# Peeling the first trip of the normalisation, layer and group loops on ACT, PE and DVE, and leaving out constant waits for zero

A Trainium2 kernel in raw Bass, reviewed for correctness before it was run.

## The reference

~~~python
import numpy as np
import jax
import jax.numpy as jnp
def _softmax(x, axis=-1):
    return jax.nn.softmax(x, axis=axis)
def _gelu(x):
    return jax.nn.gelu(x, approximate=True)
def _silu(x):
    return jax.nn.silu(x)
def _sigmoid(x):
    return jax.nn.sigmoid(x)
def _layernorm(x, axis=-1, eps=1e-05):
    m = jnp.mean(x, axis=axis, keepdims=True)
    v = jnp.var(x, axis=axis, keepdims=True)
    return (x - m) / jnp.sqrt(v + eps)
def _scatter_add(tgt, idx, src, axis=0):
    return tgt.at[idx].add(src)
def _segment_sum(src, seg, n):
    return jax.ops.segment_sum(src, seg, n)
kernel_name = 'mk_gnn_ffn_d1_gnn_r8_897ada'
def setup_inputs(seed: int=0):
    np.random.seed(seed)
    _w = jnp.asarray
    def _rec_inputs():
        import jax
        import jax.numpy as jnp
        _gk = jax.random.key(seed)
        x = -0.0003713 + 1 * jax.random.normal(jax.random.fold_in(_gk, 1), (6250, 256), jnp.float32)
        _s = jax.random.randint(jax.random.fold_in(_gk, 2), (50000,), 0, 6250, jnp.int32)
        _d = jax.random.randint(jax.random.fold_in(_gk, 3), (50000,), 0, 6250, jnp.int32)
        _loop = jnp.arange(6250, dtype=jnp.int32)
        src = jnp.concatenate([_s, _d, _loop])
        dst = jnp.concatenate([_d, _s, _loop])
        _o = jnp.argsort(dst, stable=True)
        src = src[_o]
        dst = dst[_o]
        return (x, src, dst)
    x, src, dst = _rec_inputs()
    def _L0_gnn_setup():
        import jax, jax.numpy as jnp
        import numpy as np
        N_NODES, N_EDGES, D_IN, D_HID, N_LAYERS = (6250, 100000, 256, 256, 3)
        key = jax.random.key(seed)
        k_x, k_e, k_w = jax.random.split(key, 3)
        x = jax.random.normal(k_x, (N_NODES, D_IN), dtype=jnp.float32)
        edge_index = jax.random.randint(k_e, (2, N_EDGES), 0, N_NODES, dtype=jnp.int32)
        W = jax.random.normal(k_w, (N_LAYERS, D_IN, D_HID), dtype=jnp.float32) * (1.0 / np.sqrt(D_IN))
        b = jnp.zeros((N_LAYERS, D_HID), dtype=jnp.float32)
        return {'x': x, 'edge_index': edge_index, 'W': W, 'b': b}
    _L0_gnn_all = _L0_gnn_setup()
    _L0_gnn_in = {k: v for k, v in _L0_gnn_all.items() if k in ('W', 'b')}
    del _L0_gnn_all
    def _L0_ffn_setup():
        import jax, jax.numpy as jnp
        import numpy as np
        B, T, D, H, E = (16, 512, 256, 512, 8)
        key = jax.random.key(seed)
        ks = jax.random.split(key, 5)
        x = jax.random.normal(ks[0], (B, T, D), dtype=jnp.float32)
        gate_w = jax.random.normal(ks[1], (D, E), dtype=jnp.float32) * 0.02
        gate_b = jnp.zeros((E,), dtype=jnp.float32)
        W1 = jax.random.normal(ks[2], (E, D, H), dtype=jnp.float32) * 0.02
        b1 = jnp.zeros((E, H), dtype=jnp.float32)
        W2 = jax.random.normal(ks[3], (E, H, D), dtype=jnp.float32) * 0.02
        b2 = jnp.zeros((E, D), dtype=jnp.float32)
        return {'x': x, 'gate_w': gate_w, 'gate_b': gate_b, 'W1': W1, 'b1': b1, 'W2': W2, 'b2': b2}
    _L0_ffn_all = _L0_ffn_setup()
    _L0_ffn_in = {k: v for k, v in _L0_ffn_all.items() if k in ('gate_w', 'gate_b', 'W1', 'b1', 'W2', 'b2')}
    del _L0_ffn_all
    return {'x': x, 'src': src, 'dst': dst, 'L0_gnn_W': _L0_gnn_in['W'], 'L0_gnn_b': _L0_gnn_in['b'], 'L0_ffn_gate_w': _L0_ffn_in['gate_w'], 'L0_ffn_gate_b': _L0_ffn_in['gate_b'], 'L0_ffn_W1': _L0_ffn_in['W1'], 'L0_ffn_b1': _L0_ffn_in['b1'], 'L0_ffn_W2': _L0_ffn_in['W2'], 'L0_ffn_b2': _L0_ffn_in['b2']}
def reference(x, src, dst, L0_gnn_W, L0_gnn_b, L0_ffn_gate_w, L0_ffn_gate_b, L0_ffn_W1, L0_ffn_b1, L0_ffn_W2, L0_ffn_b2):
    import jax
    import jax.numpy as jnp
    def _L0_gnn_ref(x, edge_index, W, b):
        import jax, jax.numpy as jnp
        import numpy as np
        N_NODES, N_EDGES, D_IN, D_HID, N_LAYERS = (6250, 100000, 256, 256, 3)
        N = x.shape[0]
        loops = jnp.arange(N, dtype=edge_index.dtype)
        src = jnp.concatenate([edge_index[0], loops])
        dst = jnp.concatenate([edge_index[1], loops])
        deg = jax.ops.segment_sum(jnp.ones(dst.shape, jnp.float32), dst, num_segments=N)
        dinv = jnp.where(deg > 0, jax.lax.rsqrt(deg), 0.0)
        norm = (dinv[src] * dinv[dst])[:, None]
        h = x
        for l in range(W.shape[0]):
            t = h @ W[l]
            msg = t[src] * norm
            agg = jax.ops.segment_sum(msg, dst, num_segments=N)
            h = jax.nn.relu(agg + b[l])
        return h
    def _L0_ffn_ref(x, gate_w, gate_b, W1, b1, W2, b2):
        import jax, jax.numpy as jnp
        import numpy as np
        B, T, D, H, E = (16, 512, 256, 512, 8)
        Bb, Tt, Dd = x.shape
        Ee = gate_w.shape[1]
        xf = x.reshape(-1, Dd)
        N = xf.shape[0]
        logits = xf @ gate_w + gate_b
        probs = jax.nn.softmax(logits, axis=-1)
        top2_vals, top2_idx = jax.lax.top_k(probs, 2)
        cw = jnp.zeros((N, Ee), dtype=xf.dtype).at[jnp.arange(N)[:, None], top2_idx].add(top2_vals)
        def step(acc, params):
            w1, bb1, w2, bb2, we = params
            h = jax.nn.gelu(xf @ w1 + bb1, approximate=False)
            y = h @ w2 + bb2
            return (acc + we[:, None] * y, None)
        out, _ = jax.lax.scan(step, jnp.zeros_like(xf), (W1, b1, W2, b2, cw.T))
        return out.reshape(Bb, Tt, Dd)
    edge_index = jnp.stack([src, dst])
    x = x + _L0_gnn_ref(_layernorm(x, axis=-1), edge_index, L0_gnn_W, L0_gnn_b)
    x = x + _L0_ffn_ref(_layernorm(x, axis=-1)[None], L0_ffn_gate_w, L0_ffn_gate_b, L0_ffn_W1, L0_ffn_b1, L0_ffn_W2, L0_ffn_b2)[0]
    return x
_drawn_inputs = setup_inputs
def setup_inputs(seed=0):
    import zlib
    import numpy as np
    out = dict(_drawn_inputs(seed))
    spreads = {'L0_gnn_b': (0.0, 0.1),
     'L0_ffn_gate_b': (0.0, 0.424),
     'L0_ffn_b1': (0.0, 0.8),
     'L0_ffn_b2': (0.0, 0.313)}
    factors = {'L0_ffn_W1': 2.851, 'L0_ffn_W2': 2.679}
    for name, (base, spread) in spreads.items():
        noise = np.random.default_rng([zlib.crc32(name.encode()), seed]).standard_normal(out[name].shape)
        drawn = base * np.exp(spread * noise) if base else spread * noise
        out[name] = jnp.asarray(drawn.astype(out[name].dtype))
    for name, factor in factors.items():
        out[name] = (out[name] * factor).astype(out[name].dtype)
    return out
~~~

## The kernel before

This version passed the check below.

Parts that the change does not touch are left out, as marked.

~~~python
from contextlib import ExitStack
import concourse.bass as bass
from concourse import mybir
F32, BF16, I32, U32 = mybir.dt.float32, mybir.dt.bfloat16, mybir.dt.int32, mybir.dt.uint32
ALU = mybir.AluOpType
ACT = mybir.ActivationFunctionType
AX_X = mybir.AxisListType.X
P = 128
TN = 125
FAR = 16383.0
LN_EPS = 1e-5
RING = 40
MATS = 16
HALF = RING // 2
LEAD = 8
GT = 5
SPLITS = ((0, 3), (3, 2))
NCHUNK = 6
def expert_plan(n_exp, n_hid):
    ups = [[("up", e, m, s) for m in range(n_hid) for s in range(len(SPLITS))] for e in range(n_exp)]
    downs = [[("down", e, i) for i in range(GT)] for e in range(n_exp)]
    plan = list(ups[0])
    for e in range(n_exp):
        a, b = (ups[e + 1] if e + 1 < n_exp else []), downs[e]
        n = max(len(a), len(b))
        for j in range(n):
            plan += a[j * len(a) // n:(j + 1) * len(a) // n] + b[j * len(b) // n:(j + 1) * len(b) // n]
    cost = [TN * SPLITS[u[3]][1] * 2 if u[0] == "up" else 256 * n_hid for u in plan]
    total, at, done, pieces = sum(cost), 0, 0, []
    for c in range(GT * NCHUNK):
        piece = []
        while at < len(plan) and done + cost[at] / 2 < total * (c + 1) / (GT * NCHUNK):
            piece.append(plan[at])
# ... lines 34 to 38 left out
def build(nc, x, src, dst, gnn_W, gnn_b, gate_w, gate_b, W1, b1, W2, b2, out):
    N, D = x.shape
    E = src.shape[0]
    L = gnn_W.shape[0]
    NE, _, H = W1.shape
    KD, KH = D // P, H // P
    NT = N // TN
    NG = NT // GT
    CHUNKS = -(-E // P)
    ROWS = CHUNKS + 1
    STEPS = CHUNKS + NT - 1
    SG = -(-STEPS // P)
    CG = -(-ROWS // P)
    SC = SG * P
    assert STEPS % MATS == 0 and LEAD < MATS
    assert N == NT * TN and NT == NG * GT and NG % 2 == 0 and STEPS % RING == 0 and D == 256
    assert STEPS + LEAD <= SC + P and NT <= P and E < 2 ** 24
    D3 = 3 * D
    ROUNDS = STEPS // RING
    PIECES = expert_plan(NE, KH)
    UP_N, DOWN_N = NE * KH * len(SPLITS), NE * GT
    with ExitStack() as ctx:
        def sb(name, shape, dt):
            return ctx.enter_context(nc.sbuf_tensor(name, shape, dt))
        def sem(name):
            return ctx.enter_context(nc.semaphore(name))
        src_rows = nc.dram_tensor("src_rows", (ROWS, P), I32, kind="Internal").ap()
        dst_rows = nc.dram_tensor("dst_rows", (ROWS, P), I32, kind="Internal").ap()
        table = [nc.dram_tensor(f"table{l}", (N, D3), BF16, kind="Internal").ap() for l in range(L)]
# ... lines 68 to 145 left out
        bank = [ctx.enter_context(nc.psum_tensor(f"bank{i}", [P, 512], F32)) for i in range(8)]
# ... lines 147 to 157 left out
        expert_w = sem("expert_w")
        passed = sem("passed")
        dve_seq = sem("dve_seq")
        act_seq = sem("act_seq")
# ... lines 162 to 177 left out
        lo_g = sem("lo_g")
        table0_out = [sem("table0_out0"), sem("table0_out1")]
        slot_in = [sem(f"slot_in{i}") for i in range(RING)]
        idx_ready = sem("idx_ready")
# ... lines 182 to 186 left out
        agg_done = sem("agg_done")
        agg_copied = sem("agg_copied")
        aggT_ps = sem("aggT_ps")
        aggT_copied = sem("aggT_copied")
        node_done = sem("node_done")
        pre_done = sem("pre_done")
        hid_done = sem("hid_done")
        hi_done = sem("hi_done")
        lo_done = sem("lo_done")
        rest_done = sem("rest_done")
        parts_out = [sem("parts_out0"), sem("parts_out1")]
        xn_done = sem("xn_done")
        xT_ps = sem("xT_ps")
        xT_copied = sem("xT_copied")
        gate_ps = sem("gate_ps")
# ... lines 202 to 205 left out
        cwT_copied = sem("cwT_copied")
        b2_ps = sem("b2_ps")
        acc_ready = sem("acc_ready")
        up_done = sem("up_done")
        gelu_done = sem("gelu_done")
        down_done = sem("down_done")
        added = sem("added")
        out_written = [sem("out_written0"), sem("out_written1")]
        x_t = x.rearrange("(t p) c -> p t c", p=TN)
        out_t = out.rearrange("(g t p) c -> p g t c", p=TN, t=GT)
# ... lines 216 to 219 left out
        def _(sp):
# ... lines 221 to 235 left out
            sp.dma_start(dst_c[0:ROWS - whole * P, whole, :], dst_rows[whole * P:ROWS, :]).then_inc(chunks_in, 16)
            with sp.Fori(0, L * ROUNDS) as i:
                for k in range(RING):
                    sp.wait_ge(slot_in[k], i * 16 + 16)
                    sp.sem_inc(landed, 1)
            for b in range(2):
                sp.wait_ge(out_written[b], 16 * NG // 2)
        @block.gpsimd
        def _(pool):
            nc.gpsimd.memset(pad_row[:, 0, :], int(FAR))
            nc.gpsimd.memset(pad_row[:, 1, :], 0).then_inc(pads, 1)
            nc.gpsimd.iota(iota_i[:, :], pattern=[[1, P]], base=0, channel_multiplier=0).then_inc(consts, 1)
            nc.gpsimd.iota(part_i[:, :], pattern=[[P, SG]], base=0, channel_multiplier=1).then_inc(consts, 1)
            nc.gpsimd.memset(dst_c[:, CG - 1, :], int(FAR)).then_inc(consts, 1)
            nc.gpsimd.memset(ones[:, :], 1.0).then_inc(consts, 1)
            nc.gpsimd.memset(ident[:, :], 0.0).then_inc(consts, 1)
# ... lines 252 to 267 left out
            for l in range(L):
                for b in range(2):
                    if l == 0:
                        pool.wait_ge(table0_out[b], 16 * (NG // 2))
                    else:
                        pool.wait_ge(parts_out[b], 16 * (NT // 2) * l)
                with pool.Fori(0, ROUNDS) as i:
                    for h in range(2):
                        pool.wait_ge(step_used, i * RING + (STEPS * (l + 1) + MATS + h * HALF - HALF))
                        nc.gpsimd.tensor_copy(idx_now[:, h * HALF:(h + 1) * HALF],
                                              src_step[:, bass.ds(i * RING + h * HALF, HALF)]).then_inc(idx_ready, 1)
                        pool.wait_ge(idx_ready, i * 2 + (2 * ROUNDS * l + h + 1))
                        pool.sem_inc(passed, 1)
                        for k in range(h * HALF, (h + 1) * HALF):
                            nc.gpsimd.indirect_dma_start(
# ... lines 283 to 285 left out
        def _(act):
            act.sem_inc(agg_copied, 1)
            for i in range(5):
                n = NT // 5
# ... lines 290 to 294 left out
            act.dma_start(b2_sb[:, :], b2).then_inc(small_w, 16)
            act.dma_start(b1_row[:, :], b1.rearrange("e (m p) -> (e m) p", p=P)).then_inc(small_w, 16)
            seq = [0]
            def link(ins):
                seq[0] += 1
                ins.then_inc(act_seq, 1)
                act.wait_ge(act_seq, seq[0])
            act.wait_ge(ends_ps, 1)
            for k in range(2):
                for half in range(2):
                    n = min(512, CG * P - half * 512)
                    link(nc.scalar.activation(ends_row[0:NT, k, half * 512:half * 512 + n],
                                              bank[2 * k + half][0:NT, 0:n], ACT.Copy))
            act.wait_ge(scales_ready, 1)
            with act.Fori(0, NG // 2) as i:
                for b in range(2):
                    for t in range(GT):
                        tile = i * (2 * GT) + (b * GT + t)
                        ins = nc.scalar.activation(x_all[:, bass.ds(tile, 1), :], x_all[:, bass.ds(tile, 1), :],
                                                   ACT.Identity, bias=ln_s[:, 5, bass.ds(tile, 1)],
                                                   scale=ln_s[:, 4, bass.ds(tile, 1)])
                    ins.then_inc(normed, 1)
                    act.wait_ge(normed, i * 2 + (b + 1))
                    act.wait_ge(table0_out[b], i * 16)
                    act.sem_inc(passed, 1)
                    nc.scalar.activation(parts_g[:, b, :, 0:D], x_all[:, bass.ds(i * (2 * GT) + b * GT, GT), :],
                                         ACT.Copy).then_inc(hi_g, 1)
                    act.wait_ge(lo_g, i * 2 + (b + 1))
                    act.dma_start(table[0].rearrange("(t p) c -> p t c", p=TN)[:, bass.ds(i * (2 * GT) + b * GT, GT), :],
                                  parts_g[:, b, :, :]).then_inc(table0_out[b], 16)
            for b in range(2):
                act.wait_ge(table0_out[b], 16 * (NG // 2))
            act.dma_start(w1_sb, W1.rearrange("e (k p) h -> p e k h", p=P)).then_inc(expert_w, 16)
            act.dma_start(w2_sb, W2.rearrange("e (m p) c -> p e m c", p=P)).then_inc(expert_w, 16)
            def load_own(l, t, b):
                act.dma_start(own[:, b, :], table_t[l][bass.ds(t, 1), :, :].rearrange("o p c -> (o p) c")
                              ).then_inc(own_in[b], 16)
            def load_x(t, b):
                act.dma_start(x_in[:, b, :], x_rows[bass.ds(t, 1), :, :].rearrange("o p c -> (o p) c")
                              ).then_inc(x_in_in[b], 16)
            def copy_agg(n, b):
                act.wait_ge(agg_done, n + 1)
                act.wait_ge(aggT_ps, n)
                nc.scalar.activation(agg[:, :], agg_ps[b][:, 0:D], ACT.Copy).then_inc(agg_copied, 1)
            def copy_aggT(n):
                act.wait_ge(aggT_ps, n + 1)
                act.wait_ge(node_done, n)
                nc.scalar.activation(aggT[:, :, :], small_ps[:, 0:KD * P].rearrange("p (k n) -> p k n", k=KD),
                                     ACT.Copy).then_inc(aggT_copied, 1)
            def tile_body(l, n, t, b, more):
                copy_agg(n, b)
                if more:
                    load_own(l, t + 2, b)
                copy_aggT(n)
                act.wait_ge(pre_done, n + 1)
                act.wait_ge(rest_done, n)
                nc.scalar.activation(hid[:, :], pre[:, :], ACT.Relu, scale=dinv[:, bass.ds(t, 1)]).then_inc(hid_done, 1)
                act.wait_ge(hid_done, n + 1)
                act.wait_ge(parts_out[b], (n - b) * 8)
                nc.scalar.activation(parts[:, b, 0:D], hid[0:TN, :], ACT.Copy).then_inc(hi_done, 1)
                act.wait_ge(lo_done, n + 1)
                act.dma_start(table_t[l + 1][bass.ds(t, 1), :, :].rearrange("o p c -> (o p) c"),
                              parts[:, b, :]).then_inc(parts_out[b], 16)
            for l in range(L - 1):
                if l:
                    for b in range(2):
                        act.wait_ge(parts_out[b], 16 * (NT // 2) * l)
                for b in range(2):
                    load_own(l, b, b)
                with act.Fori(0, NT // 2 - 1) as i:
                    for b in range(2):
                        tile_body(l, i * 2 + (NT * l + b), i * 2 + b, b, True)
                for b in range(2):
                    tile_body(l, NT * l + NT - 2 + b, NT - 2 + b, b, False)
            l = L - 1
            for b in range(2):
                act.wait_ge(parts_out[b], 16 * (NT // 2) * l)
            for b in range(2):
                load_own(l, b, b)
                load_x(b, b)
            def experts(gf, bf, pieces):
                for piece in pieces:
                    for u in piece:
                        if u[0] == "up":
                            _, e, m, s = u
                            no = e * KH * len(SPLITS) + m * len(SPLITS) + s
                            t0, tn = SPLITS[s]
                            act.wait_ge(up_done, gf * UP_N + (no + 1))
                            if m == 0 and s == 0:
                                act.wait_ge(down_done, gf * DOWN_N + GT * e)
                            nc.scalar.activation(hT[:, e % 2, m, t0 * TN:(t0 + tn) * TN], up_ps[no % 2][:, 0:tn * TN],
                                                 ACT.Gelu, bias=b1_sb[:, e, m:m + 1]).then_inc(gelu_done, 1)
            def group(g0, b, with_tiles, with_experts):
                for k in range(GT):
                    t = g0 * GT + k
                    n = t + NT * l
                    tb = (b * GT + k) % 2
                    pc = PIECES[k * NCHUNK:(k + 1) * NCHUNK] if with_experts else [[]] * NCHUNK
                    ex = (g0 - 1, 1 - b)
                    if with_tiles:
                        copy_agg(n, tb)
                        if with_tiles != "last" or k < GT - 2:
                            load_own(l, t + 2, tb)
                    experts(*ex, pc[0:1])
# ... lines 399 to 401 left out
                    if with_tiles:
                        if with_tiles != "last" or k < GT - 2:
                            act.wait_ge(acc_ready, 2 * t + 1)
                            load_x(t + 2, tb)
                    experts(*ex, pc[2:3])
                    if with_tiles:
                        act.wait_ge(xT_ps, t + 1)
                        nc.scalar.activation(xT[:, b, :, k * TN:(k + 1) * TN],
                                             small_ps[:, 0:KD * TN].rearrange("p (k n) -> p k n", k=KD),
                                             ACT.Copy).then_inc(xT_copied, 1)
                    experts(*ex, pc[3:4])
                    if with_tiles:
                        act.wait_ge(logits_done, t + 1)
                        nc.scalar.activation(gate[:, 1, :], gate[:, 0, :], ACT.Exp, bias=st[:, 12:13],
                                             accum_out=st[:, 13:14]).then_inc(exp_done, 1)
                    experts(*ex, pc[4:5])
                    if with_tiles:
                        act.wait_ge(cwT_ps, t + 1)
                        act.wait_ge(b2_ps, t)
                        nc.scalar.activation(cwT[:, :], small_ps[0:NE, 0:TN], ACT.Copy).then_inc(cwT_copied, 1)
                    experts(*ex, pc[5:6])
                if with_experts:
                    act.wait_ge(added, (g0 - 1) * DOWN_N + (DOWN_N + 2))
                    dst_ap = out_t[:, bass.ds(g0 - 1, 1), :, :].rearrange("p o t c -> p (o t) c")
                    act.dma_start(dst_ap, acc[:, 1 - b, :, :]).then_inc(out_written[1 - b], 16)
            group(0, 0, "first", False)
            with act.Fori(0, (NG - 2) // 2) as i:
                group(i * 2 + 1, 1, "mid", True)
                group(i * 2 + 2, 0, "mid", True)
            group(NG - 1, 1, "last", True)
            group(NG, 0, None, True)
        @block.tensor
        def _(pe):
            pe.sem_inc(down_done, GT)
            pe.wait_ge(consts, 9)
            pe.wait_ge(diag_ready, 2 * CG)
            for k in range(2):
                for g in range(CG):
                    ins = nc.tensor.matmul(bank[2 * k + g // 4][0:NT, (g % 4) * P:(g % 4 + 1) * P], ones[:, 0:NT],
                                           diag[:, k, g, :], start=True, stop=True)
            ins.then_inc(ends_ps, 1)
            pe.wait_ge(wide_ready, 1)
            nc.tensor.matmul(bank[4][:, 0:NT], wide[:, 0, :], tri[:, :], start=True, stop=True)
            nc.tensor.matmul(bank[5][:, 0:NT], wide[:, 1, :], ident[0:NT, 0:NT], start=True,
                             stop=True).then_inc(first_ps, 1)
            pe.wait_ge(small_w, 96)
            nc.tensor.transpose(bank[6][:, 0:NE * KH], b1_row[:, :], ident[0:NE * KH, 0:NE * KH]).then_inc(b1_turned, 1)
# ... lines 449 to 457 left out
                return lo, hi
            pe.wait_ge(steps_ready, 3)
            nc.tensor.matmul(bank[7][:, 0:NT], ident_b[:, :], ident_b[:, 0:NT], start=True, stop=False)
            with pe.Fori(0, NT) as t:
                lo, hi = bounds_of(t)
                with pe.Fori(lo, hi) as s:
                    pe.wait_ge(edge_m_ready, s + 1)
                    nc.tensor.matmul(bank[7][:, 0:NT], edge_m[:, bass.ds((s % MATS) * P, P)],
                                     one_at[:, bass.ds(t * -1 + (NT - 1), NT)], start=False,
                                     stop=False).then_inc(step_used, 1)
            nc.tensor.matmul(bank[7][:, 0:NT], ident_b[:, :], ident_b[:, 0:NT], start=False,
                             stop=True).then_inc(deg_done, 1)
            def aggregate(l, n, t, b):
                pe.wait_ge(own_in[b], (n - b) * 8 + 16)
                pe.wait_ge(agg_copied, n)
                ps = agg_ps[b][:, 0:D]
                nc.tensor.matmul(ps, ident_b[0:TN, :], own[:, b, 0:D], start=True, stop=False)
                nc.tensor.matmul(ps, ident_b[0:TN, :], own[:, b, D:2 * D], start=False, stop=False)
                lo, hi = bounds_of(t)
                with pe.Fori(lo, hi) as s:
                    pe.wait_ge(edge_m_ready, s + (STEPS * (l + 1) + 1))
                    pe.wait_ge(landed, s + (STEPS * l + 1))
                    slot = s % RING
                    for j in range(3):
                        ins = nc.tensor.matmul(ps, edge_m[:, bass.ds((s % MATS) * P, P)],
                                               msg[:, bass.ds(slot * D3 + j * D, D)], start=False, stop=False)
                    ins.then_inc(step_used, 1)
                nc.tensor.matmul(ps, ident_b[0:TN, :], own[:, b, 2 * D:3 * D], start=False,
                                 stop=True).then_inc(agg_done, 1)
            def turn_agg(n):
                pe.wait_ge(agg_copied, n + 2)
                for k in range(KD):
                    ins = nc.tensor.transpose(small_ps[:, k * P:(k + 1) * P], agg[:, k * P:(k + 1) * P], ident[:, :])
                ins.then_inc(aggT_ps, 1)
            def weigh(l, n):
                pe.wait_ge(aggT_copied, n + 1)
                pe.wait_ge(pre_done, n)
                for k in range(KD):
                    ins = nc.tensor.matmul(node_ps[:, 0:D], aggT[:, k, :], w_sb[:, l, k, :], start=(k == 0),
                                           stop=(k == KD - 1))
                ins.then_inc(node_done, 1)
            pe.wait_ge(small_w, 96)
            pe.wait_ge(scales_ready, 1)
            for l in range(L - 1):
                with pe.Fori(0, NT // 2) as i:
                    for b in range(2):
                        t = i * 2 + b
                        n = i * 2 + (NT * l + b)
                        aggregate(l, n, t, b)
                        turn_agg(n)
                        weigh(l, n)
            l = L - 1
            pe.wait_ge(expert_w, 32)
            def experts(gf, bf, pieces):
                for piece in pieces:
                    for u in piece:
                        if u[0] == "up":
                            _, e, m, s = u
                            no = e * KH * len(SPLITS) + m * len(SPLITS) + s
                            t0, tn = SPLITS[s]
                            pe.wait_ge(gelu_done, gf * UP_N + (no + 1))
                            for k in range(KD):
                                ins = nc.tensor.matmul(up_ps[no % 2][:, 0:tn * TN], w1_sb[:, e, k, m * P:(m + 1) * P],
                                                       xT[:, bf, k, t0 * TN:(t0 + tn) * TN], start=(k == 0),
                                                       stop=(k == KD - 1))
                            ins.then_inc(up_done, 1)
                        else:
                            _, e, i = u
                            no = e * GT + i
                            pe.wait_ge(gelu_done, gf * UP_N + ((e + 1) * KH * len(SPLITS) + 2))
                            pe.wait_ge(added, gf * DOWN_N + (no + 1))
                            for m in range(KH):
                                ins = nc.tensor.matmul(down_ps[no % 2][0:TN, 0:D], hT[:, e % 2, m, i * TN:(i + 1) * TN],
                                                       w2_sb[:, e, m, :], start=(m == 0), stop=(m == KH - 1))
                            ins.then_inc(down_done, 1)
            def group(g0, b, with_tiles, with_experts):
                for k in range(GT):
                    t = g0 * GT + k
                    n = t + NT * l
                    pc = PIECES[k * NCHUNK:(k + 1) * NCHUNK] if with_experts else [[]] * NCHUNK
                    ex = (g0 - 1, 1 - b)
                    if with_tiles:
                        aggregate_last(n, t, (b * GT + k) % 2)
                    if with_experts and k == 0:
                        pe.wait_ge(xT_copied, g0 * GT)
                    experts(*ex, pc[0:1])
                    if with_tiles:
                        turn_agg(n)
                    experts(*ex, pc[1:2])
                    if with_tiles:
                        pe.wait_ge(acc_ready, 2 * t)
                        weigh(l, n)
                    experts(*ex, pc[2:3])
                    if with_tiles:
                        pe.wait_ge(xn_done, t + 1)
                        for c in range(KD):
                            ins = nc.tensor.transpose(small_ps[:, c * TN:(c + 1) * TN], xn[:, c * P:(c + 1) * P],
                                                      ident[0:TN, 0:TN])
                        ins.then_inc(xT_ps, 1)
                    experts(*ex, pc[3:4])
                    if with_tiles:
                        pe.wait_ge(xT_copied, t + 1)
                        for c in range(KD):
                            ins = nc.tensor.matmul(small_ps[0:TN, 0:NE], xT[:, b, c, k * TN:(k + 1) * TN],
                                                   gw_sb[:, c, :], start=(c == 0), stop=(c == KD - 1))
                        ins.then_inc(gate_ps, 1)
                    experts(*ex, pc[4:5])
                    if with_tiles:
                        pe.wait_ge(cw_done, t + 1)
                        nc.tensor.transpose(small_ps[0:NE, 0:TN], cw[:, b, k, :],
                                            ident[0:TN, 0:TN]).then_inc(cwT_ps, 1)
                    experts(*ex, pc[5:6])
                    if with_tiles:
                        pe.wait_ge(cwT_copied, t + 1)
                        nc.tensor.matmul(node_ps[0:TN, 0:D], cwT[:, :], b2_sb[:, :], start=True,
                                         stop=True).then_inc(b2_ps, 1)
            def aggregate_last(n, t, b):
                aggregate(l, n, t, b)
            group(0, 0, "first", False)
            with pe.Fori(0, (NG - 2) // 2) as i:
                group(i * 2 + 1, 1, "mid", True)
                group(i * 2 + 2, 0, "mid", True)
            group(NG - 1, 1, "last", True)
            group(NG, 0, None, True)
        @block.vector
        def _(dve):
            dve.sem_inc(step_used, MATS)
            dve.sem_inc(gelu_done, 2)
            dve.sem_inc(added, 2)
            base, at = [0], [0]
            def link(ins):
                at[0] += 1
                ins.then_inc(dve_seq, 1)
                dve.wait_ge(dve_seq, base[0] + at[0])
            V = nc.vector
            def link_alone(ins):
                link(ins)
                dve.sem_inc(passed, 1)
            def rsqrt(y, v, tmp):
                link(V.tensor_scalar(y.bitcast(I32), v.bitcast(I32), 1, None, ALU.logical_shift_right))
# ... lines 598 to 645 left out
            for i in range(5):
                dve.wait_ge(x_loaded[i], 16)
            with dve.Fori(0, NT // 5) as i:
                for j in range(5):
                    ins = V.bn_stats(stats[:, bass.ds(i * 5 + j, 1), :].rearrange("p o s -> p (o s)"),
# ... lines 651 to 679 left out
            def edge_matrices(l, t):
                lo = dve.value_load(bounds[0:1, 1, bass.ds(t, 1)], min_val=0, max_val=STEPS - 1)
                hi = dve.value_load(bounds[0:1, 1, bass.ds(t + 1, 1)], min_val=1, max_val=STEPS)
                with dve.Fori(lo, hi) as s:
                    edge_matrix(l, s)
            with dve.Fori(0, STEPS // 8) as i:
                for k in range(8):
                    edge_matrix(-1, i * 8 + k)
# ... lines 688 to 694 left out
                                   op0=ALU.mult, op1=ALU.mult).then_inc(scales_ready, 1)
            start = at[0]
            with dve.Fori(0, NG // 2) as i:
                for b in range(2):
                    part = x_all[:, bass.ds(i * (2 * GT) + b * GT, GT), :]
                    dve.wait_ge(hi_g, i * 2 + (b + 1))
                    base[0], at[0] = start + i * 4, 2 * b
                    link_alone(V.tensor_tensor(part, part, parts_g[:, b, :, 0:D], ALU.subtract))
                    link(V.tensor_copy(parts_g[:, b, :, D:2 * D], part))
                    V.tensor_tensor(parts_g[:, b, :, 2 * D:3 * D], part, parts_g[:, b, :, D:2 * D],
                                    ALU.subtract).then_inc(lo_g, 1)
            start += 4 * (NG // 2)
            def before(l, n, t):
                dve.wait_ge(node_done, n + 1)
                dve.wait_ge(hid_done, n)
                V.scalar_tensor_tensor(out=pre[:, :], in0=node_ps[:, 0:D], scalar=dinv[:, bass.ds(t, 1)],
                                       in1=bias_sb[:, l, :], op0=ALU.mult, op1=ALU.add).then_inc(pre_done, 1)
            for l in range(L - 1):
                with dve.Fori(0, NT // 2) as i:
                    for b in range(2):
                        n = i * 2 + (NT * l + b)
                        edge_matrices(l, i * 2 + b)
                        before(l, n, i * 2 + b)
                        dve.wait_ge(hi_done, n + 1)
                        V.tensor_tensor(rest[0:TN, :], hid[0:TN, :], parts[:, b, 0:D], ALU.subtract).then_inc(rest_done, 1)
                        dve.wait_ge(rest_done, n + 1)
                        base[0], at[0] = start + i * 2, b
                        link(V.tensor_copy(parts[:, b, D:2 * D], rest[0:TN, :]))
                        V.tensor_tensor(parts[:, b, 2 * D:3 * D], rest[0:TN, :], parts[:, b, D:2 * D],
                                        ALU.subtract).then_inc(lo_done, 1)
                start += NT
            l = L - 1
            def experts(gf, bf, pieces):
                for piece in pieces:
                    for u in piece:
                        if u[0] == "down":
                            _, e, i = u
                            no = e * GT + i
                            dve.wait_ge(down_done, gf * DOWN_N + (no + 1 + GT))
                            if e:
                                dve.wait_ge(added, gf * DOWN_N + (no - GT + 1 + 2))
                            V.scalar_tensor_tensor(out=acc[:, bf, i, :], in0=down_ps[no % 2][0:TN, 0:D],
                                                   scalar=cw[:, bf, i, e:e + 1], in1=acc[:, bf, i, :],
                                                   op0=ALU.mult, op1=ALU.add).then_inc(added, 1)
            LINKS = 25
            def group(g0, b, with_tiles, with_experts):
                for k in range(GT):
                    t = g0 * GT + k
                    n = t + NT * l
                    tb = (b * GT + k) % 2
                    pc = PIECES[k * NCHUNK:(k + 1) * NCHUNK] if with_experts else [[]] * NCHUNK
                    ex = (g0 - 1, 1 - b)
                    base[0], at[0] = t * LINKS + start, 0
                    x2 = acc[:, b, k, :]
                    if with_tiles:
                        edge_matrices(l, t)
                    experts(*ex, pc[0:2])
                    if with_tiles:
                        dve.wait_ge(node_done, n + 1)
                        V.scalar_tensor_tensor(out=pre[:, :], in0=node_ps[:, 0:D], scalar=dinv[:, bass.ds(t, 1)],
                                               in1=bias_sb[:, l, :], op0=ALU.mult, op1=ALU.add).then_inc(pre_done, 1)
                        dve.wait_ge(pre_done, n + 1)
                        dve.wait_ge(x_in_in[tb], (t - tb) * 8 + 16)
                        if k == 0:
                            dve.wait_ge(out_written[b], (g0 - b) * 8)
                        V.scalar_tensor_tensor(out=x2, in0=pre[0:TN, :], scalar=0.0, in1=x_in[:, tb, :],
                                               op0=ALU.max, op1=ALU.add).then_inc(acc_ready, 1)
                        dve.wait_ge(acc_ready, 2 * t + 1)
                        link_alone(V.bn_stats(st[:, 0:6], x2))
                        link(V.bn_aggr(st[:, 6:8], st[:, 0:6]))
                        link(V.tensor_scalar(st[:, 7:8], st[:, 7:8], LN_EPS, None, ALU.add))
                        rsqrt(st[:, 8:9], st[:, 7:8], st[:, 15:16])
                        dve.wait_ge(xT_ps, t)
                        V.tensor_scalar(xn[:, :], x2, st[:, 6:7], st[:, 8:9], ALU.subtract, ALU.mult).then_inc(xn_done, 1)
                    experts(*ex, pc[2:4])
                    if with_tiles:
                        dve.wait_ge(gate_ps, t + 1)
                        link(V.tensor_tensor(gate[:, 0, :], small_ps[0:TN, 0:NE], gb_sb[0:TN, :], ALU.add))
                        link(V.tensor_reduce(st[:, 9:10], gate[:, 0, :], AX_X, ALU.max))
                        V.tensor_scalar(st[:, 12:13], st[:, 9:10], -1.0, None, ALU.mult).then_inc(logits_done, 1)
                        dve.wait_ge(exp_done, t + 1)
                        link(V.reciprocal(st[:, 14:15], st[:, 13:14]))
                        link_alone(V.tensor_scalar(gate[:, 2, :], gate[:, 1, :], st[:, 14:15], None, ALU.mult))
                        link_alone(V.max(gate[:, 3, :], gate[:, 2, :]))
                        link(V.max_index(top_i[:, :], gate[:, 3, :], gate[:, 2, :]))
                        link(V.tensor_copy(st[:, 10:12], top_i[:, 0:2]))
                        link(V.tensor_scalar(gate[:, 4, :], iota_f[0:TN, 0:NE], st[:, 10:11], gate[:, 3, 0:1],
                                             ALU.is_equal, ALU.mult))
                        link(V.tensor_scalar(gate[:, 5, :], iota_f[0:TN, 0:NE], st[:, 11:12], gate[:, 3, 1:2],
                                             ALU.is_equal, ALU.mult))
                        V.tensor_tensor(cw[:, b, k, :], gate[:, 4, :], gate[:, 5, :], ALU.add).then_inc(cw_done, 1)
                        while at[0] < LINKS:
                            link(V.memset(st[:, 15:16], 0.0))
                    experts(*ex, pc[4:6])
                    if with_tiles:
                        dve.wait_ge(b2_ps, t + 1)
                        V.tensor_tensor(x2, node_ps[0:TN, 0:D], x2, ALU.add).then_inc(acc_ready, 1)
                        if k == GT - 1:
                            dve.wait_ge(acc_ready, 2 * t + 2)
            group(0, 0, "first", False)
            with dve.Fori(0, (NG - 2) // 2) as i:
                group(i * 2 + 1, 1, "mid", True)
                group(i * 2 + 2, 0, "mid", True)
            group(NG - 1, 1, "last", True)
            group(NG, 0, None, True)
_INS = ['x', 'src', 'dst', 'L0_gnn_W', 'L0_gnn_b', 'L0_ffn_gate_w', 'L0_ffn_gate_b', 'L0_ffn_W1', 'L0_ffn_b1',
        'L0_ffn_W2', 'L0_ffn_b2']
def kernel(**inputs):
    import numpy as _np
    import concourse.bacc as _bacc
    from concourse import mybir as _mybir
    from concourse.bass_utils import run_bass_kernel_spmd as _run
    nc = _bacc.Bacc("TRN2", target_bir_lowering=False, num_devices=1)
    arrays, args = {}, []
    for name in _INS:
        a = _np.ascontiguousarray(inputs[name])
        arrays[f"in_{name}_dram"] = a
        args.append(nc.dram_tensor(f"in_{name}_dram", a.shape, _mybir.dt.from_np(a.dtype), kind="ExternalInput").ap())
    args.append(nc.dram_tensor("out_0_dram", inputs['x'].shape, _mybir.dt.float32, kind="ExternalOutput").ap())
# ... lines 814 to 817 left out
~~~

## The change

Several waits compare a semaphore with a value that is zero on the first trip of a loop, where there is no earlier user of the buffer to wait for. The change runs those first trips as straight-line code with Python integers. A helper, `wait`, emits nothing when the value is a constant that is not positive. The remaining loops start at 1, and the group loop is shifted by one so that groups 0, 1, 8, 9 and 10 are unrolled and groups 2 to 7 stay in the loop.

~~~diff
--- before.py
+++ after.py
@@ -15,8 +15,11 @@
 LEAD = 8
 GT = 5
 SPLITS = ((0, 3), (3, 2))
 NCHUNK = 6
+def wait(eng, sem, value):
+    if not isinstance(value, int) or value > 0:
+        eng.wait_ge(sem, value)
 def expert_plan(n_exp, n_hid):
     ups = [[("up", e, m, s) for m in range(n_hid) for s in range(len(SPLITS))] for e in range(n_exp)]
     downs = [[("down", e, i) for i in range(GT)] for e in range(n_exp)]
     plan = list(ups[0])
@@ -305,24 +308,28 @@
                     n = min(512, CG * P - half * 512)
                     link(nc.scalar.activation(ends_row[0:NT, k, half * 512:half * 512 + n],
                                               bank[2 * k + half][0:NT, 0:n], ACT.Copy))
             act.wait_ge(scales_ready, 1)
-            with act.Fori(0, NG // 2) as i:
+            def norm_groups(i):
                 for b in range(2):
                     for t in range(GT):
                         tile = i * (2 * GT) + (b * GT + t)
                         ins = nc.scalar.activation(x_all[:, bass.ds(tile, 1), :], x_all[:, bass.ds(tile, 1), :],
                                                    ACT.Identity, bias=ln_s[:, 5, bass.ds(tile, 1)],
                                                    scale=ln_s[:, 4, bass.ds(tile, 1)])
                     ins.then_inc(normed, 1)
                     act.wait_ge(normed, i * 2 + (b + 1))
-                    act.wait_ge(table0_out[b], i * 16)
-                    act.sem_inc(passed, 1)
+                    if not isinstance(i, int):
+                        act.wait_ge(table0_out[b], i * 16)
+                        act.sem_inc(passed, 1)
                     nc.scalar.activation(parts_g[:, b, :, 0:D], x_all[:, bass.ds(i * (2 * GT) + b * GT, GT), :],
                                          ACT.Copy).then_inc(hi_g, 1)
                     act.wait_ge(lo_g, i * 2 + (b + 1))
                     act.dma_start(table[0].rearrange("(t p) c -> p t c", p=TN)[:, bass.ds(i * (2 * GT) + b * GT, GT), :],
                                   parts_g[:, b, :, :]).then_inc(table0_out[b], 16)
+            norm_groups(0)
+            with act.Fori(1, NG // 2) as i:
+                norm_groups(i)
             for b in range(2):
                 act.wait_ge(table0_out[b], 16 * (NG // 2))
             act.dma_start(w1_sb, W1.rearrange("e (k p) h -> p e k h", p=P)).then_inc(expert_w, 16)
             act.dma_start(w2_sb, W2.rearrange("e (m p) c -> p e m c", p=P)).then_inc(expert_w, 16)
@@ -333,25 +340,25 @@
                 act.dma_start(x_in[:, b, :], x_rows[bass.ds(t, 1), :, :].rearrange("o p c -> (o p) c")
                               ).then_inc(x_in_in[b], 16)
             def copy_agg(n, b):
                 act.wait_ge(agg_done, n + 1)
-                act.wait_ge(aggT_ps, n)
+                wait(act, aggT_ps, n)
                 nc.scalar.activation(agg[:, :], agg_ps[b][:, 0:D], ACT.Copy).then_inc(agg_copied, 1)
             def copy_aggT(n):
                 act.wait_ge(aggT_ps, n + 1)
-                act.wait_ge(node_done, n)
+                wait(act, node_done, n)
                 nc.scalar.activation(aggT[:, :, :], small_ps[:, 0:KD * P].rearrange("p (k n) -> p k n", k=KD),
                                      ACT.Copy).then_inc(aggT_copied, 1)
             def tile_body(l, n, t, b, more):
                 copy_agg(n, b)
                 if more:
                     load_own(l, t + 2, b)
                 copy_aggT(n)
                 act.wait_ge(pre_done, n + 1)
-                act.wait_ge(rest_done, n)
+                wait(act, rest_done, n)
                 nc.scalar.activation(hid[:, :], pre[:, :], ACT.Relu, scale=dinv[:, bass.ds(t, 1)]).then_inc(hid_done, 1)
                 act.wait_ge(hid_done, n + 1)
-                act.wait_ge(parts_out[b], (n - b) * 8)
+                wait(act, parts_out[b], (n - b) * 8)
                 nc.scalar.activation(parts[:, b, 0:D], hid[0:TN, :], ACT.Copy).then_inc(hi_done, 1)
                 act.wait_ge(lo_done, n + 1)
                 act.dma_start(table_t[l + 1][bass.ds(t, 1), :, :].rearrange("o p c -> (o p) c"),
                               parts[:, b, :]).then_inc(parts_out[b], 16)
@@ -360,9 +367,11 @@
                     for b in range(2):
                         act.wait_ge(parts_out[b], 16 * (NT // 2) * l)
                 for b in range(2):
                     load_own(l, b, b)
-                with act.Fori(0, NT // 2 - 1) as i:
+                for b in range(2):
+                    tile_body(l, NT * l + b, b, b, True)
+                with act.Fori(1, NT // 2 - 1) as i:
                     for b in range(2):
                         tile_body(l, i * 2 + (NT * l + b), i * 2 + b, b, True)
                 for b in range(2):
                     tile_body(l, NT * l + NT - 2 + b, NT - 2 + b, b, False)
@@ -380,9 +389,9 @@
                             no = e * KH * len(SPLITS) + m * len(SPLITS) + s
                             t0, tn = SPLITS[s]
                             act.wait_ge(up_done, gf * UP_N + (no + 1))
                             if m == 0 and s == 0:
-                                act.wait_ge(down_done, gf * DOWN_N + GT * e)
+                                wait(act, down_done, gf * DOWN_N + GT * e)
                             nc.scalar.activation(hT[:, e % 2, m, t0 * TN:(t0 + tn) * TN], up_ps[no % 2][:, 0:tn * TN],
                                                  ACT.Gelu, bias=b1_sb[:, e, m:m + 1]).then_inc(gelu_done, 1)
             def group(g0, b, with_tiles, with_experts):
                 for k in range(GT):
@@ -416,19 +425,21 @@
                                              accum_out=st[:, 13:14]).then_inc(exp_done, 1)
                     experts(*ex, pc[4:5])
                     if with_tiles:
                         act.wait_ge(cwT_ps, t + 1)
-                        act.wait_ge(b2_ps, t)
+                        wait(act, b2_ps, t)
                         nc.scalar.activation(cwT[:, :], small_ps[0:NE, 0:TN], ACT.Copy).then_inc(cwT_copied, 1)
                     experts(*ex, pc[5:6])
                 if with_experts:
                     act.wait_ge(added, (g0 - 1) * DOWN_N + (DOWN_N + 2))
                     dst_ap = out_t[:, bass.ds(g0 - 1, 1), :, :].rearrange("p o t c -> p (o t) c")
                     act.dma_start(dst_ap, acc[:, 1 - b, :, :]).then_inc(out_written[1 - b], 16)
             group(0, 0, "first", False)
-            with act.Fori(0, (NG - 2) // 2) as i:
+            group(1, 1, "mid", True)
+            with act.Fori(1, (NG - 2) // 2) as i:
+                group(i * 2, 0, "mid", True)
                 group(i * 2 + 1, 1, "mid", True)
-                group(i * 2 + 2, 0, "mid", True)
+            group(NG - 2, 0, "mid", True)
             group(NG - 1, 1, "last", True)
             group(NG, 0, None, True)
         @block.tensor
         def _(pe):
@@ -468,9 +479,9 @@
             nc.tensor.matmul(bank[7][:, 0:NT], ident_b[:, :], ident_b[:, 0:NT], start=False,
                              stop=True).then_inc(deg_done, 1)
             def aggregate(l, n, t, b):
                 pe.wait_ge(own_in[b], (n - b) * 8 + 16)
-                pe.wait_ge(agg_copied, n)
+                wait(pe, agg_copied, n)
                 ps = agg_ps[b][:, 0:D]
                 nc.tensor.matmul(ps, ident_b[0:TN, :], own[:, b, 0:D], start=True, stop=False)
                 nc.tensor.matmul(ps, ident_b[0:TN, :], own[:, b, D:2 * D], start=False, stop=False)
                 lo, hi = bounds_of(t)
@@ -490,23 +501,25 @@
                     ins = nc.tensor.transpose(small_ps[:, k * P:(k + 1) * P], agg[:, k * P:(k + 1) * P], ident[:, :])
                 ins.then_inc(aggT_ps, 1)
             def weigh(l, n):
                 pe.wait_ge(aggT_copied, n + 1)
-                pe.wait_ge(pre_done, n)
+                wait(pe, pre_done, n)
                 for k in range(KD):
                     ins = nc.tensor.matmul(node_ps[:, 0:D], aggT[:, k, :], w_sb[:, l, k, :], start=(k == 0),
                                            stop=(k == KD - 1))
                 ins.then_inc(node_done, 1)
             pe.wait_ge(small_w, 96)
             pe.wait_ge(scales_ready, 1)
             for l in range(L - 1):
-                with pe.Fori(0, NT // 2) as i:
+                def pair(i):
                     for b in range(2):
-                        t = i * 2 + b
                         n = i * 2 + (NT * l + b)
-                        aggregate(l, n, t, b)
+                        aggregate(l, n, i * 2 + b, b)
                         turn_agg(n)
                         weigh(l, n)
+                pair(0)
+                with pe.Fori(1, NT // 2) as i:
+                    pair(i)
             l = L - 1
             pe.wait_ge(expert_w, 32)
             def experts(gf, bf, pieces):
                 for piece in pieces:
@@ -544,9 +557,9 @@
                     if with_tiles:
                         turn_agg(n)
                     experts(*ex, pc[1:2])
                     if with_tiles:
-                        pe.wait_ge(acc_ready, 2 * t)
+                        wait(pe, acc_ready, 2 * t)
                         weigh(l, n)
                     experts(*ex, pc[2:3])
                     if with_tiles:
                         pe.wait_ge(xn_done, t + 1)
@@ -573,11 +586,13 @@
                                          stop=True).then_inc(b2_ps, 1)
             def aggregate_last(n, t, b):
                 aggregate(l, n, t, b)
             group(0, 0, "first", False)
-            with pe.Fori(0, (NG - 2) // 2) as i:
+            group(1, 1, "mid", True)
+            with pe.Fori(1, (NG - 2) // 2) as i:
+                group(i * 2, 0, "mid", True)
                 group(i * 2 + 1, 1, "mid", True)
-                group(i * 2 + 2, 0, "mid", True)
+            group(NG - 2, 0, "mid", True)
             group(NG - 1, 1, "last", True)
             group(NG, 0, None, True)
         @block.vector
         def _(dve):
@@ -705,13 +720,13 @@
                                     ALU.subtract).then_inc(lo_g, 1)
             start += 4 * (NG // 2)
             def before(l, n, t):
                 dve.wait_ge(node_done, n + 1)
-                dve.wait_ge(hid_done, n)
+                wait(dve, hid_done, n)
                 V.scalar_tensor_tensor(out=pre[:, :], in0=node_ps[:, 0:D], scalar=dinv[:, bass.ds(t, 1)],
                                        in1=bias_sb[:, l, :], op0=ALU.mult, op1=ALU.add).then_inc(pre_done, 1)
             for l in range(L - 1):
-                with dve.Fori(0, NT // 2) as i:
+                def pair(i):
                     for b in range(2):
                         n = i * 2 + (NT * l + b)
                         edge_matrices(l, i * 2 + b)
                         before(l, n, i * 2 + b)
@@ -721,8 +736,11 @@
                         base[0], at[0] = start + i * 2, b
                         link(V.tensor_copy(parts[:, b, D:2 * D], rest[0:TN, :]))
                         V.tensor_tensor(parts[:, b, 2 * D:3 * D], rest[0:TN, :], parts[:, b, D:2 * D],
                                         ALU.subtract).then_inc(lo_done, 1)
+                pair(0)
+                with dve.Fori(1, NT // 2) as i:
+                    pair(i)
                 start += NT
             l = L - 1
             def experts(gf, bf, pieces):
                 for piece in pieces:
@@ -755,17 +773,17 @@
                                                in1=bias_sb[:, l, :], op0=ALU.mult, op1=ALU.add).then_inc(pre_done, 1)
                         dve.wait_ge(pre_done, n + 1)
                         dve.wait_ge(x_in_in[tb], (t - tb) * 8 + 16)
                         if k == 0:
-                            dve.wait_ge(out_written[b], (g0 - b) * 8)
+                            wait(dve, out_written[b], (g0 - b) * 8)
                         V.scalar_tensor_tensor(out=x2, in0=pre[0:TN, :], scalar=0.0, in1=x_in[:, tb, :],
                                                op0=ALU.max, op1=ALU.add).then_inc(acc_ready, 1)
                         dve.wait_ge(acc_ready, 2 * t + 1)
                         link_alone(V.bn_stats(st[:, 0:6], x2))
                         link(V.bn_aggr(st[:, 6:8], st[:, 0:6]))
                         link(V.tensor_scalar(st[:, 7:8], st[:, 7:8], LN_EPS, None, ALU.add))
                         rsqrt(st[:, 8:9], st[:, 7:8], st[:, 15:16])
-                        dve.wait_ge(xT_ps, t)
+                        wait(dve, xT_ps, t)
                         V.tensor_scalar(xn[:, :], x2, st[:, 6:7], st[:, 8:9], ALU.subtract, ALU.mult).then_inc(xn_done, 1)
                     experts(*ex, pc[2:4])
                     if with_tiles:
                         dve.wait_ge(gate_ps, t + 1)
@@ -791,11 +809,13 @@
                         V.tensor_tensor(x2, node_ps[0:TN, 0:D], x2, ALU.add).then_inc(acc_ready, 1)
                         if k == GT - 1:
                             dve.wait_ge(acc_ready, 2 * t + 2)
             group(0, 0, "first", False)
-            with dve.Fori(0, (NG - 2) // 2) as i:
+            group(1, 1, "mid", True)
+            with dve.Fori(1, (NG - 2) // 2) as i:
+                group(i * 2, 0, "mid", True)
                 group(i * 2 + 1, 1, "mid", True)
-                group(i * 2 + 2, 0, "mid", True)
+            group(NG - 2, 0, "mid", True)
             group(NG - 1, 1, "last", True)
             group(NG, 0, None, True)
 _INS = ['x', 'src', 'dst', 'L0_gnn_W', 'L0_gnn_b', 'L0_ffn_gate_w', 'L0_ffn_gate_b', 'L0_ffn_W1', 'L0_ffn_b1',
         'L0_ffn_W2', 'L0_ffn_b2']
~~~

## The check

The check is the build for the chip, then a run in the instruction-level simulator with its race detector on. The run must end, and the outputs must be finite and agree with the reference within bounds. The ways it can end:

A. it passes
B. a data race: two accesses to the same memory (SBUF, PSUM or DRAM) that nothing orders, a PSUM bank conflict among them
C. a semaphore race: a wait that different increments can meet, or an increment or clear that is not ordered with a wait and can change what the wait sees
D. deadlock or hang: instructions wait on each other for ever, whether the build finds the cycle, the simulator stops, or the run times out
E. NaN or inf turns up in an output or on the way
F. wrong values: finite, but they differ from the reference by more than the check allows
G. a read of memory that was never written or still holds another tile's data, or an access out of bounds
H. the build refuses the kernel: no space, an operand or instruction that the hardware rules do not allow, or a check of the builder such as low-precision accumulation
I. the chip stops the program with an error

## The review, before the run

Sizes: N = 6250, so NT = 50, GT = 5 and NG = 10. L = 3, UP_N = 64, DOWN_N = 40.

**Loop coverage.**
- Normalisation: `norm_groups(0)` plus `Fori(1, 5)` gives i = 0..4, as before.
- ACT layers: `tile_body` for tiles 0 and 1, `Fori(1, 24)` for tiles 2..47, then the old tail for 48 and 49.
- PE and DVE layers: `pair(0)` plus `Fori(1, 25)` gives tiles 0..49 on both engines.
- Groups: 0, 1, then i = 1..3 gives (2,3), (4,5), (6,7), then 8, 9 and 10. All three engines use the same sequence, and b equals the parity of g0 in each call.
- Group 8 is "mid", so it prefetches tiles 42..46. Group 9 is "last" and prefetches 47..49. Nothing is loaded twice or skipped.

**Dropped waits.** The helper drops a wait only for a Python int that is not positive; a loop expression still reaches `wait_ge`. The dropped cases all have value 0, so they ordered nothing before:
- At n = 0: `aggT_ps`, `node_done`, `rest_done`, `agg_copied`, `pre_done` and `hid_done`.
- At t = 0: `b2_ps`, `acc_ready` and `xT_ps`.
- `parts_out[b]` at l = 0 for n = b. At l = 1 the value is 400 = 16·25, so that wait stays.
- `out_written[b]` for g0 = 0 and g0 = 1. Group 2 waits for 16, posted at the end of group 1. Group 9 waits for 64, which is groups 1, 3, 5 and 7.
- `down_done` at gf = 0, e = 0. At e = 1 it waits for 5, met by `pe.sem_inc(down_done, GT)`. At e = 2 it waits for 10, which is all the downs of e = 0, before `hT[:, 0]` is reused.

**The omitted `passed` increment.** On the integer trip the code also skips `act.sem_inc(passed, 1)`. No visible line waits on `passed`, and it is raised by three engines, so it does not look like a counter with an expected value. The copy into `parts_g` still follows `act.wait_ge(normed, i * 2 + (b + 1))` directly. That is the form used safely elsewhere, for example `hid_done` before the copy from `hid`. The first use of each `parts_g[:, b]` has no outstanding DMA reader.

**Semaphore counts.** No other increment is added or removed, and each engine keeps its instruction order. `dve_seq` in `pair(0)` waits for start + b + 1, continuing from `start`. `start += NT` still follows both pieces. In the groups, `base[0] = t * LINKS + start` is correct for integer t and for i·10 + k. No new cycle between engines appears.

**Python scoping.** `pair` closes over `l` and `start`, but it is called in the same pass of the layer loop, before either changes. The old local `t` on PE became the argument `i * 2 + b`.

**Integer indices.** `bass.ds` with an integer start was already used by `load_own(l, b, b)`, by the tail calls of `tile_body`, and by group 0. Group 0 also exercised the bounds loads and inner loops with constant t. Shapes match the dynamic form.

**Buffers and banks.** `agg_ps`, `small_ps`, `node_ps`, `up_ps` and `down_ps` keep the same owners and real waits. The setup users of those banks are still fenced by `scales_ready`. The accumulation flags and the arithmetic are unchanged.

**Least trusted place.** In the shifted loop, `group(i * 2, 0, "mid", True)` makes `g0 - 1` equal i·2 − 1. This is an expression with a negative constant, which the old loop did not produce. It feeds `gf * UP_N + (no + 1)` and `out_t[:, bass.ds(g0 - 1, 1), :, :]`. For i = 1..3 it is 1, 3 and 5, and the smallest wait on `up_done` is 65, so every value is valid. Subtraction and negative factors are already used, as in `t * -1 + (NT - 1)`. Only an unusual range check or lowering in the builder could object. Extra value loads in straight-line code could raise register use, but their lifetimes end with each inner loop.

Chances: A 0.91, B 0.02, C 0.015, D 0.015, E 0.002, F 0.01, G 0.008, H 0.018, I 0.002.

Forecast: A

## The result

The version passed the check.

## Which parts matter

Each of these was run through the same check:

- the change without its part at lines 325 to 353 (from `for b in range(2):`) of the kernel before: deadlocked ("DeadlockException: Deadlock detected! / simulate(): machine quiescent with 9 timeline(s) still parked — deadlock: /   core 0 I-15520: parked on SemWait { wait: SyncWait { sync_type: semaphore, id: 129, ant_name: Some("hi_g"), wait_mode: sem_ge_reg, wait_value: None, wait_reg: Some("DVE_tmp_9707") }, receive_overhead_ns: 11 }")
- the change without its part at lines 364 to 430 (from `with act.Fori(0, NT // 2 - 1) as i:`) of the kernel before: passed the check

## Why

The change holds because every trip still runs exactly once on each engine, and every wait it removes asked for zero.

**The normalisation peel.** `norm_groups(0)` and `act.Fori(1, NG // 2)` cover i = 0..4. The DVE partner loop is unchanged and expects ten `hi_g` increments. On the integer trip the code leaves out `act.wait_ge(table0_out[b], i * 16)`, whose value would be 0: no transfer out of `parts_g[:, b]` exists yet. From i = 1 the wait returns and asks for i · 16.

The first run with a part left out shows what the calls carry. It keeps `def norm_groups(i):` but leaves out `norm_groups(0)` and the loop after it. In code order, ACT has `act.wait_ge(scales_ready, 1)`, then nothing, then `act.wait_ge(table0_out[b], 16 * (NG // 2))`. DVE posts `scales_ready` and then reaches `dve.wait_ge(hi_g, i * 2 + (b + 1))`. The only increments of `hi_g` in the printed code are inside the uncalled function, so DVE waits for ACT. ACT's next wait needs transfers that the same function starts. The tool names `hi_g` and the register `DVE_tmp_9707`, which fits the DVE loop. It does not name the other eight parked timelines. The same part also restored four plain waits on ACT, but the missing calls already account for the stop.

**The layer loops.** On ACT, tiles 0 and 1 are peeled, the loop covers 2..47, and the tail covers 48 and 49. On PE and DVE, `pair(0)` and `Fori(1, NT // 2)` cover 0..49. A start of 0 after `pair(0)` would have repeated two tiles and raised the semaphores of those tiles twice (not run). At layer 1 the buffer wait on `parts_out[b]` has the value 50 · 8 = 400 = 16 · 25, so `wait` keeps it.

**The link counts.** `pair(0)` on DVE gives `base[0] = start`, with links at start + 1 and start + 2. `Fori` trip 1 continues at start + 3. `start += NT` matches 50 links per layer. Moving that line ahead of the loop would have raised the waits by 50 beyond the count (not run).

**The shifted group loop.** Groups run 0, 1, (2, 3), (4, 5), (6, 7), 8, 9, 10, and `b` keeps the parity of `g0`. `out_written[b]` is awaited at `(g0 - b) * 8`: 16 for group 2 and 64 for group 9. These are met by the output writes of group 0 and of groups 1, 3, 5 and 7, each of which ACT starts at the end of the next group's call. Passing `b = 1` to `group(NG - 2, ...)` would have switched the half of `acc` and `xT` (not run).

**Mixed loop forms.** The second run with a part left out returns ACT to its old layer and group loops while PE and DVE keep the new ones, and it passes. In these loops the semaphore values are computed from quantities such as `n`, `t`, `g0` and `gf`, which are the same on each trip in either form. This also shows that the ACT peels there, and the dropping of the plain waits for zero that they allow, are not needed for a pass.

**Not settled.** No run leaves out the PE or DVE peels, or any single dropped wait. None shows that removing waits for zero gained anything. The skipped `passed` increment was never tested alone, though the pass shows that its count is not needed on that trip.

## On a chip

No run on a chip is shown. From the code, the DMA semaphores of reused buffers are as before: `table0_out[b]` and `parts_out[b]`, for example, are one per slot, with at most one transfer in flight on each. The Trainium skill's "DMA: Bandwidth & Descriptors" asks for one semaphore per in-flight slot, and the change alters nothing there, but real timing and the larger straight-line code remain untested.

## The review in hindsight

The forecast was right. Two steps decided it. One was counting the trips on every engine, for the groups "0, 1, then i = 1..3 gives (2,3), (4,5), (6,7), then 8, 9 and 10". The other was listing each wait that the helper drops with its value and finding only zeros, while keeping 400 = 16·25 at layer 1.

The place named as least trusted, the expression i·2 − 1 in `group(i * 2, 0, "mid", True)`, was a fair suspicion, because the old loop never produced a negative constant there. The pass closes it.

There is one real flaw. For the wait on `normed` directly before the copy, the review cites "the form used safely elsewhere, for example `hid_done` before the copy from `hid`". In the kernel before, `act.wait_ge(parts_out[b], (n - b) * 8)` stood between that wait and the copy. The direct form on the first trips is itself a product of this change, so it proves nothing. An untouched example was available: `dve.wait_ge(rest_done, n + 1)` directly before the copy that reads `rest`.

## What to carry to other kernels

When a first trip is peeled, count the trips of every engine that shares a semaphore with the loop, and check that the function holding the body is called for all of them. A body left uncalled here parked its partner on `hi_g`. The run with ACT's old loops passed with the engines writing the same trips in different loop forms; where forms differ, check that the semaphore values per trip agree. For each wait left out, work out its value on that trip and confirm that it is zero, later layers included.
